# A change to a kernel

A Trainium2 kernel in Tile for eight cores. Each change is traced through the code before it is run; then its result is given, and at the end why.

## The inputs

From the reference program:

~~~python
kernel_name = 'mk_prb_d1_jaxref_r2_76ea37'
_drawn_inputs = setup_float32
def setup_float32(seed: int=0):
    np.random.seed(seed)
    _w = jnp.asarray
    def _L0_attn_setup():
        import jax, jax.numpy as jnp
        import numpy as np
        HEADS = 8
        KS = 4
        ST = 2
        key = jax.random.key(0)
        k1, k2, k3, k4 = jax.random.split(key, 4)
        B, L, C = (8, 1024, 512)
        s = C ** (-0.5)
        x = jax.random.normal(k1, (B, L, C), dtype=jnp.float32)
        w_qkv = jax.random.normal(k2, (C, 3 * C), dtype=jnp.float32) * s
        w_out = jax.random.normal(k3, (C, C), dtype=jnp.float32) * s
        b_out = jax.random.normal(k4, (C,), dtype=jnp.float32)
        return {'x': x, 'w_qkv': w_qkv, 'w_out': w_out, 'b_out': b_out}
    _L0_attn_in = _L0_attn_setup()
    def _L0_ffn_setup():
        import jax, jax.numpy as jnp
        import numpy as np
        BLOCK = 16
        _GRID = jnp.array([0.0, 0.5, 1.0, 1.5, 2.0, 3.0, 4.0, 6.0], dtype=jnp.float32)
        _MID = jnp.array([0.25, 0.75, 1.25, 1.75, 2.5, 3.5, 5.0], dtype=jnp.float32)
        def fp4_quant_dequant(x):
            shape = x.shape
            xb = x.reshape(shape[:-1] + (shape[-1] // BLOCK, BLOCK))
            scale = jnp.max(jnp.abs(xb), axis=-1, keepdims=True) / 6.0
            scale = jnp.maximum(scale, jnp.float32(1e-12))
            xn = xb / scale
            idx = jnp.searchsorted(_MID, jnp.abs(xn))
            q = _GRID[idx] * jnp.sign(xn) * scale
            return q.reshape(shape)
        def fp4_linear(x, w):
            xq = fp4_quant_dequant(x)
            wq = fp4_quant_dequant(w)
            return jnp.einsum('bsk,nk->bsn', xq, wq)
        key = jax.random.key(0)
        k1, k2, k3, k4 = jax.random.split(key, 4)
        H, I = (512, 1408)
        x = jax.random.normal(k1, (4, 2048, H), dtype=jnp.float32)
        w_gate = jax.random.normal(k2, (I, H), dtype=jnp.float32) * 0.02
        w_up = jax.random.normal(k3, (I, H), dtype=jnp.float32) * 0.02
        w_down = jax.random.normal(k4, (H, I), dtype=jnp.float32) * 0.02
        return {'x': x, 'w_gate': w_gate, 'w_up': w_up, 'w_down': w_down}
    _L0_ffn_in = _L0_ffn_setup()
    _d = {'L0_attn_x': _L0_attn_in['x'], 'L0_attn_w_qkv': _L0_attn_in['w_qkv'], 'L0_attn_w_out': _L0_attn_in['w_out'], 'L0_attn_b_out': _L0_attn_in['b_out'], 'L0_ffn_w_gate': _L0_ffn_in['w_gate'], 'L0_ffn_w_up': _L0_ffn_in['w_up'], 'L0_ffn_w_down': _L0_ffn_in['w_down']}
    _x0 = _d['L0_attn_x']
    _d['L0_attn_x'] = jax.random.normal(jax.random.fold_in(jax.random.key(0), 1), (8, 1024, 512), dtype=_x0.dtype)
    del _x0
    return _d
def setup_float32(seed=0):
    import zlib
    import numpy as np
    out = dict(_drawn_inputs(seed))
    spreads = {}
    factors = {}
    for name, (base, spread) in spreads.items():
        noise = np.random.default_rng([zlib.crc32(name.encode()), seed]).standard_normal(out[name].shape)
        drawn = base * np.exp(spread * noise) if base else spread * noise
        out[name] = jnp.asarray(drawn.astype(out[name].dtype))
    for name, factor in factors.items():
        out[name] = (out[name] * factor).astype(out[name].dtype)
    return out
def setup_inputs():
    return {k: jnp.asarray(v).astype(jnp.bfloat16) for k, v in setup_float32(0).items()}
~~~

## The kernel

This version passes the check below.

~~~python
import concourse.bass as bass
import concourse.tile as tile
from concourse import mybir
A = mybir.AluOpType
AF = mybir.ActivationFunctionType
AX = mybir.AxisListType
bf = mybir.dt.bfloat16
f32 = mybir.dt.float32
f16 = mybir.dt.float16
u16 = mybir.dt.uint16
_CORES = ("core_a", "core_b", "hbm")
SCALE = 512.0 ** -0.5
EPS = 1e-5
def input_shard_spec():
    return {
        "L0_attn_x": (_CORES, None, None),
        "L0_ffn_w_gate": (_CORES, None),
        "L0_ffn_w_up": (_CORES, None),
        "L0_ffn_w_down": (_CORES, None),
    }
def kernel(tc: tile.TileContext, ins: dict, outs: list) -> None:
    nc = tc.nc
    V, S, G, T = nc.vector, nc.scalar, nc.gpsimd, nc.tensor
    x = ins["L0_attn_x"].rearrange("b (t p) c -> p (b t) c", p=128)
    wqkv = ins["L0_attn_w_qkv"].rearrange("(k p) n -> p k n", p=128)
    wout = ins["L0_attn_w_out"].rearrange("(k p) n -> p k n", p=128)
    bout = ins["L0_attn_b_out"]
    wg, wu, wd = ins["L0_ffn_w_gate"], ins["L0_ffn_w_up"], ins["L0_ffn_w_down"]
    ov = outs[0].rearrange("b (t p) c -> p b t c", p=128)
    groups = [list(range(8))]
    with (
        tc.sbuf_pool(name="cst", bufs=1) as P,
        tc.sbuf_pool(name="wk", bufs=2) as WK,
        tc.psum_pool(name="ps", bufs=2) as PS,
    ):
        X = P.tile([128, 8, 512], bf, name="X")
        W = P.tile([128, 4, 1536], bf, name="W")
        WO = P.tile([128, 4, 512], bf, name="WO")
        WLQ = P.tile([128, 8192], bf, name="WLQ", tag="P64")
        WL, WQ = WLQ[:, 0:2240], WLQ[:, 2240:4480]
        y_w = WLQ[:, 4480:6720].bitcast(f16).rearrange("p (b e) -> p b e", e=16)
        bb = P.tile([128, 512], bf, name="bb")
        nc.sync.dma_start(out=X[:, 0, :], in_=x[:, 0, :])
        nc.sync.dma_start(out=WL[:, 0:512], in_=wg[0:128, :])
        nc.sync.dma_start(out=WL[0:48, 512:1024], in_=wg[128:176, :])
        nc.sync.dma_start(out=WL[48:128, 512:1024], in_=wu[0:80, :])
        nc.sync.dma_start(out=WL[0:96, 1024:1536], in_=wu[80:176, :])
        nc.sync.dma_start(out=WL[96:128, 1024:1536], in_=wu[0:32, :])
        nc.sync.dma_start(out=WL[0:64, 1536:2240], in_=wd[:, 0:704])
        nc.sync.dma_start(out=WL[64:128, 1536:2240], in_=wd[:, 704:1408])
        nc.sync.dma_start(out=X[:, 1, :], in_=x[:, 1, :])
        nc.sync.dma_start(out=W[:, :, 1024:1536], in_=wqkv[:, :, 1024:1536])
        for t in range(2, 8):
            nc.sync.dma_start(out=X[:, t, :], in_=x[:, t, :])
        nc.sync.dma_start(out=W[:, :, 0:1024], in_=wqkv[:, :, 0:1024])
        nc.sync.dma_start(out=bb[:], in_=bout[:].partition_broadcast(128))
        nc.sync.dma_start(out=WO[:], in_=wout)
        ident = P.tile([128, 128], bf, name="ident")
        G.memset(ident[:], 0.0)
        G.affine_select(out=ident[:], in_=ident[:], pattern=[[-1, 128]], compare_op=A.not_equal,
                        fill=1.0, base=0, channel_multiplier=1)
        eps = P.tile([128, 1], f32, name="eps")
        V.memset(eps[:], EPS)
        hot = P.tile([128, 32], f32, name="hot")
        G.memset(hot[:], 1.0)
        G.affine_select(out=hot[:], in_=hot[:], pattern=[[-4, 32]], compare_op=A.is_ge,
                        fill=0.0, base=0, channel_multiplier=1)
        G.affine_select(out=hot[:], in_=hot[:], pattern=[[4, 32]], compare_op=A.is_ge,
                        fill=0.0, base=3, channel_multiplier=-1)
        hot8 = P.tile([128, 8], f32, name="hot8")
        V.tensor_reduce(out=hot8[:], in_=hot[:].rearrange("p (c g) -> p g c", g=8), axis=AX.X, op=A.add)
        hot16 = P.tile([128, 16], f32, name="hot16")
        V.tensor_reduce(out=hot16[:], in_=hot[:].rearrange("p (c g) -> p g c", g=16), axis=AX.X, op=A.add)
        mneg = P.tile([128, 64, 8], bf, name="mneg")
        V.tensor_scalar(out=mneg[:], in0=hot8[:].unsqueeze(1).to_broadcast([128, 64, 8]),
                        scalar1=1.0, scalar2=1e30, op0=A.subtract, op1=A.mult)
        m01 = P.tile([128, 16, 4], bf, name="m01")
        V.tensor_copy(out=m01[:], in_=hot16[:].unsqueeze(2).to_broadcast([128, 16, 4]))
        r4 = P.tile([128, 4, 32], f32, name="r4")
        G.memset(r4[:], 0.0)
        G.affine_select(out=r4[:], in_=r4[:], pattern=[[-1, 4], [-4, 32]], compare_op=A.not_equal,
                        fill=1.0, base=0, channel_multiplier=1)
        res = P.tile([128, 4], f32, name="res")
        V.tensor_reduce(out=res[:], in_=r4[:], axis=AX.X, op=A.add)
        wide = P.tile([128, 136], bf, name="wide")
        G.memset(wide[:], 0.0)
        G.affine_select(out=wide[:], in_=wide[:], pattern=[[-1, 136]], compare_op=A.not_equal,
                        fill=1.0, base=4, channel_multiplier=1)
        sel = P.tile([128, 4, 136], bf, name="sel")
        for j in range(4):
            V.tensor_scalar(out=sel[:, j, :], in0=wide[:], scalar1=res[:, j:j + 1], scalar2=None, op0=A.mult)
        def quant(dst, src, nb, tag):
            am = WK.tile([128, nb], f32, name="am", tag="am" + tag, bufs=1 if tag == "w" else 2)
            V.tensor_reduce(out=am[:], in_=src.rearrange("p (b e) -> p b e", e=16), axis=AX.X,
                            op=A.max, apply_absolute_value=True)
            b1 = 1 if tag == "w" else 2
            ti = WK.tile([128, nb], f32, name="ti", tag="ti" + tag, bufs=b1)
            V.tensor_scalar(out=ti[:], in0=am[:], scalar1=2.0 ** 14 / 6.0, scalar2=2.0 ** 14 * 1e-12,
                            op0=A.mult, op1=A.max)
            iv = WK.tile([128, nb], f32, name="iv", tag="iv" + tag, bufs=b1)
            V.reciprocal(out=iv[:], in_=ti[:])
            y = y_w if tag == "w" else WK.tile([128, nb, 16], f16, name="y", tag="y" + tag, bufs=b1)
            V.tensor_tensor(out=y[:], in0=src.rearrange("p (b e) -> p b e", e=16),
                            in1=iv[:].unsqueeze(2).to_broadcast([128, nb, 16]), op=A.mult)
            yb = y[:].rearrange("p b e -> p (b e)").bitcast(u16)
            V.tensor_scalar(out=yb, in0=yb, scalar1=255, scalar2=None, op0=A.add)
            V.tensor_scalar(out=yb, in0=yb, scalar1=0xFE00, scalar2=None, op0=A.bitwise_and)
            G.tensor_tensor(out=dst.rearrange("p (b e) -> p b e", e=16), in0=y[:],
                            in1=ti[:].unsqueeze(2).to_broadcast([128, nb, 16]), op=A.mult)
        xnT = P.tile([128, 4, 1024], bf, name="xnT")
        xqT = P.tile([128, 4, 1024], bf, name="xqT")
        def layernorm(t):
            st = WK.tile([128, 6], f32, name="st")
            V.bn_stats(out=st[:], in_=X[:, t, :])
            mv = WK.tile([128, 2], f32, name="mv")
            V.bn_aggr(out=mv[:], in_=st[:])
            sd = WK.tile([128, 1], f32, name="sd")
            S.activation(out=sd[:], in_=mv[:, 1:2], func=AF.Sqrt, bias=eps[:], scale=1.0)
            rs = WK.tile([128, 1], f32, name="rs")
            V.reciprocal(out=rs[:], in_=sd[:])
            xn = WK.tile([128, 512], bf, name="xn", bufs=8)
            V.tensor_scalar(out=xn[:], in0=X[:, t, :], scalar1=mv[:, 0:1], scalar2=rs[:],
                            op0=A.subtract, op1=A.mult)
            tp = PS.tile([128, 8, 128], bf, name="tp")
            for k in range(4):
                T.transpose(tp[:, k, :], xn[:, 128 * k:128 * k + 128], ident[:])
            S.copy(out=xnT[:, :, 128 * t:128 * t + 128], in_=tp[:, 0:4, :])
            return xn
        def xquant(t, xn):
            xq = WK.tile([128, 512], bf, name="xq")
            quant(xq[:], xn[:], 32, "x")
            tp = PS.tile([128, 8, 128], bf, name="tp")
            for k in range(4):
                T.transpose(tp[:, k, :], xq[:, 128 * k:128 * k + 128], ident[:])
            S.copy(out=xqT[:, :, 128 * t:128 * t + 128], in_=tp[:, 0:4, :])
        xns = {0: layernorm(0)}
        quant(WQ, WL, 140, "w")
        GUs = P.tile([128, 4, 352], bf, name="GUs")
        WDs = P.tile([128, 11, 64], bf, name="WDs")
        GU = P.tile([128, 8, 4, 352], bf, name="GU")
        WD = P.tile([128, 8, 11, 64], bf, name="WD")
        for rt in range(3):
            n = 128 if rt < 2 else 96
            tp = PS.tile([128, 8, 128], bf, name="tp")
            for k in range(4):
                T.transpose(tp[:, k, :], WQ[:, 512 * rt + 128 * k:512 * rt + 128 * k + 128], ident[:])
            V.tensor_copy(out=GUs[:, :, 128 * rt:128 * rt + n], in_=tp[:, 0:4, 0:n])
        tp = PS.tile([128, 8, 128], bf, name="tp")
        for m in range(5):
            T.transpose(tp[:, m, :], WQ[:, 1536 + 128 * m:1664 + 128 * m], ident[:])
        for hh in range(2):
            T.transpose(tp[64 * hh:64 * hh + 64, 5, 0:64], WQ[64 * hh:64 * hh + 64, 2176:2240],
                        ident[64 * hh:64 * hh + 64, 64 * hh:64 * hh + 64])
        V.tensor_copy(out=WDs[:, 0:10, :].rearrange("p (h m) f -> p h m f", h=2),
                      in_=tp[:, 0:5, :].rearrange("p m (h f) -> p h m f", h=2))
        V.tensor_copy(out=WDs[:, 10, :], in_=tp[:, 5, 0:64])
        for dst, src, pat in ((GU, GUs, "R p k f -> S p R k f"), (WD, WDs, "R p k f -> S p R k f")):
            with tc.collective(replica_groups=groups, shared_outs=[dst[:]], sems=1) as cc:
                inc = cc.remote_dma_broadcast_einops(dst[:], src[:], remote_sem=cc.sems[0], repeat=pat)
                cc.wait_inc(cc.sems[0], inc, acquire=[dst[:]])
        xb = P.tile([128, 8, 512], f32, name="xb")
        cnt = P.tile([128, 3], f32, name="cnt")
        G.memset(cnt[:], 2.0)
        G.memset(cnt[0:2, 0:1], 1.0)
        G.affine_select(out=cnt[:, 2:3], in_=cnt[:, 2:3], pattern=[[0, 1]], compare_op=A.is_ge,
                        fill=1.0, base=125, channel_multiplier=-1)
        bc = P.tile([128, 3, 512], bf, name="bc")
        for c in range(3):
            G.tensor_scalar(out=bc[:, c, :], in0=bb[:], scalar1=cnt[:, c:c + 1], scalar2=1.0,
                            op0=A.mult, op1=A.mult)
        for t in range(8):
            c = 0 if t == 0 else 2 if t == 7 else 1
            G.tensor_tensor(out=xb[:, t, :], in0=X[:, t, :], in1=bc[:, c, :], op=A.add)
        QK = P.tile([128, 2, 4, 1032], bf, name="QK", tag="QK")
        VE = P.tile([128, 8, 512], bf, name="VE")
        VO = P.tile([128, 8, 512], bf, name="VO")
        G.memset(QK[:, :, :, 1024:1032], 0.0)
        G.memset(VO[96:128, 7, :], 0.0)
        for t in range(1, 8):
            xns[t] = layernorm(t)
        for u in range(4):
            pr = PS.tile([128, 2, 512], f32, name="pr")
            for a in range(2):
                t = 2 * u + a
                for k in range(4):
                    T.matmul(pr[:, a, :], lhsT=xnT[:, k, 128 * t:128 * t + 128], rhs=W[:, k, 1024:1536],
                             start=k == 0, stop=k == 3)
            S.copy(out=VE[:, 2 * u:2 * u + 2, :], in_=pr[:])
        nc.sync.dma_start(out=VO[0:126, :, :], in_=VE[2:128, :, :])
        nc.sync.dma_start(out=VO[126:128, 0:7, :], in_=VE[0:2, 1:8, :])
        for hf in range(2):
            for hp in range(4):
                pr = PS.tile([128, 2, 512], f32, name="pr")
                for a in range(2):
                    for k in range(4):
                        T.matmul(pr[:, a, :], lhsT=W[:, k, 512 * a + 128 * hp:512 * a + 128 * hp + 128],
                                 rhs=xnT[:, k, 512 * hf:512 * hf + 512], start=k == 0, stop=k == 3)
                S.copy(out=QK[:, :, hp, 512 * hf:512 * hf + 512], in_=pr[:])
        for t in range(8):
            xquant(t, xns[t])
        oT = P.tile([128, 4, 1024], bf, name="oT")
        P64 = P.tile([128, 2, 64, 16, 4], bf, name="P64", tag="P64")
        for hf in range(2):
            Sc = WK.tile([128, 64, 4], f32, name="Sc")
            for ps in range(2):
                pr = PS.tile([128, 2, 512], f32, name="pr")
                for hb in range(2):
                    T.matmul(pr[:, hb, :], lhsT=ident[:], rhs=mneg[:].rearrange("p a b -> p (a b)"),
                             start=True, stop=False, skip_group_check=True)
                for tl in range(4):
                    for hp in range(4):
                        for hb in range(2):
                            for b in range(4):
                                t0 = 512 * hf + 128 * tl + 32 * b + 2 * ps
                                c0 = (tl * 4 + hp) * 32
                                T.matmul(
                                    pr[32 * b:32 * b + 32, hb, c0:c0 + 32].rearrange("p (i g) -> p i g", i=4),
                                    lhsT=QK[64 * hb:64 * hb + 64, 0, hp, t0:t0 + 32],
                                    rhs=QK[64 * hb:64 * hb + 64, 1, hp, t0:t0 + 32].rearrange("p (g i) -> p i g", i=4),
                                    start=False, stop=True, skip_group_check=True)
                V.tensor_reduce(out=Sc[:, 32 * ps:32 * ps + 32, :].rearrange("p t i -> p (t i)"),
                                in_=pr[:].rearrange("p h (n g) -> p (h n) g", g=8), axis=AX.X, op=A.max)
            mx = WK.tile([128, 64], f32, name="mx")
            V.tensor_reduce(out=mx[:], in_=Sc[:], axis=AX.X, op=A.max)
            V.tensor_tensor(out=Sc[:], in0=Sc[:], in1=mx[:].unsqueeze(2).to_broadcast([128, 64, 4]), op=A.subtract)
            Ex = WK.tile([128, 64, 4], f32, name="Ex")
            S.activation(out=Ex[:], in_=Sc[:], func=AF.Exp, scale=SCALE)
            sm = WK.tile([128, 64], f32, name="sm")
            V.tensor_reduce(out=sm[:], in_=Ex[:], axis=AX.X, op=A.add)
            V.reciprocal(out=sm[:], in_=sm[:])
            Pc = WK.tile([128, 4, 64], bf, name="Pc")
            V.tensor_tensor(out=Pc[:].rearrange("p i t -> p t i"), in0=Ex[:],
                            in1=sm[:].unsqueeze(2).to_broadcast([128, 64, 4]), op=A.mult)
            pt = PS.tile([128, 512], f32, name="acc")
            ptv = pt[:, 0:256].rearrange("p (t j) -> p t j", j=4)
            for j in range(4):
                for i in range(4):
                    o = 4 - (i - j)
                    T.matmul(ptv[:, :, j], lhsT=sel[:, j, o:o + 128], rhs=Pc[:, i, :],
                             start=i == 0, stop=i == 3)
            PTb = WK.tile([128, 64, 4], bf, name="PTb")
            V.tensor_copy(out=PTb[:], in_=ptv)
            V.tensor_tensor(out=P64[:, hf, :, :, :],
                            in0=PTb[:].unsqueeze(2).to_broadcast([128, 64, 16, 4]),
                            in1=m01[:].unsqueeze(1).to_broadcast([128, 64, 16, 4]), op=A.mult)
        for ps in range(2):
            vt = VE if ps == 0 else VO
            for tp2 in range(4):
                pr = PS.tile([128, 2, 512], f32, name="pr")
                for tl2 in range(2):
                    t = 2 * tp2 + tl2
                    hf, tl = t // 4, t % 4
                    for hp in range(4):
                        for hb in range(2):
                            for r in range(2):
                                c0 = (tl2 * 4 + hp) * 64
                                ti = ((ps * 2 + hb) * 4 + tl) * 4 + hp
                                T.matmul(pr[64 * hb:64 * hb + 64, r, c0:c0 + 64],
                                         lhsT=vt[64 * r:64 * r + 64, t, 128 * hp + 64 * hb:128 * hp + 64 * hb + 64],
                                         rhs=P64[64 * r:64 * r + 64, hf, ti, :, :].rearrange("p g j -> p (g j)"),
                                         start=True, stop=True, skip_group_check=True)
                for tl2 in range(2):
                    t = 2 * tp2 + tl2
                    src = pr[:, :, 256 * tl2:256 * tl2 + 256].rearrange("p r (h q) -> p h r q", h=4)
                    if ps == 0:
                        S.copy(out=oT[:, :, 128 * t:128 * t + 128].rearrange("p h (r q) -> p h r q", r=2), in_=src)
                    elif t < 7:
                        d = oT[:, :, 128 * t + 2:128 * t + 130].rearrange("p h (r q) -> p h r q", r=2)
                        V.tensor_tensor(out=d, in0=src, in1=d, op=A.add)
                    else:
                        for r, n in ((0, 64), (1, 60)):
                            d = oT[:, :, 898 + 64 * r:898 + 64 * r + n]
                            V.tensor_tensor(out=d, in0=src[:, :, r, 0:n], in1=d, op=A.add)
        EV = P.tile([128, 2, 8, 512], bf, name="EV", tag="QK")
        for t in range(8):
            tok = slice(128 * t, 128 * t + 128)
            h = WK.tile([128, 1408], bf, name="h")
            for c in range(4):
                pr = PS.tile([128, 2, 512], f32, name="pr")
                for k in range(4):
                    for a in range(2):
                        T.matmul(pr[:, a, 0:352].rearrange("p (r f) -> p r f", r=2),
                                 lhsT=xqT[:, k, tok], rhs=GU[:, 2 * c:2 * c + 2, k, 176 * a:176 * a + 176],
                                 start=k == 0, stop=k == 3)
                s = WK.tile([128, 352], bf, name="s")
                S.activation(out=s[:], in_=pr[:, 0, 0:352], func=AF.Silu)
                V.tensor_tensor(out=h[:, 352 * c:352 * c + 352], in0=pr[:, 1, 0:352], in1=s[:], op=A.mult)
            hq = h
            quant(hq[:], h[:], 88, "h")
            hT = WK.tile([128, 11, 128], bf, name="hT")
            hq2 = hq[:].rearrange("p (h f) -> p h f", h=2)
            for part in (range(0, 6), range(6, 11)):
                tp = PS.tile([128, 8, 128], bf, name="tp")
                for n, ch in enumerate(part):
                    if ch < 10:
                        T.transpose(tp[:, n, :], hq2[:, ch // 5, 128 * (ch % 5):128 * (ch % 5) + 128], ident[:])
                    else:
                        for hh in range(2):
                            T.transpose(tp[64 * hh:64 * hh + 64, n, :], hq2[:, hh, 640:704], ident[:])
                if part[0] == 0:
                    V.tensor_copy(out=hT[:, 0:6, :], in_=tp[:, 0:6, :])
                else:
                    S.copy(out=hT[:, 6:11, :], in_=tp[:, 0:5, :])
            acc = PS.tile([128, 512], f32, name="acc")
            for hp in range(4):
                T.matmul(acc[:], lhsT=oT[:, hp, tok], rhs=WO[:, hp, :], start=hp == 0, stop=False)
            for ch in range(11):
                T.matmul(acc[:].rearrange("p (r f) -> p r f", r=8), lhsT=hT[:, ch, :], rhs=WD[:, :, ch, :],
                         start=False, stop=ch == 10)
            ot = WK.tile([128, 512], bf, name="ot")
            V.tensor_tensor(out=ot[:], in0=acc[:], in1=xb[:, t, :], op=A.add)
            ev = EV[:, t % 2, :, :]
            with tc.collective(replica_groups=groups, shared_outs=[ev], sems=1) as cc:
                inc = cc.remote_dma_broadcast_einops(ev, ot[:], remote_sem=cc.sems[0], repeat="R p f -> S p R f")
                cc.wait_inc(cc.sems[0], inc, acquire=[ev])
            nc.sync.dma_start(out=ov[:, :, t, :], in_=ev)
~~~

## The check

Each version is built for the chip and then run in the instruction-level simulator with its race detector on. The run must end, and the outputs must be finite and agree with the reference within bounds. A version can fail by a data race, a semaphore race, a deadlock, NaN or inf, wrong values, a read of memory that it has not written, or a refusal by the build. The simulator fills memory that was never written with NaN and refuses most reads of bytes that still belong to an earlier tile. Tile gives a tile its slot at its first write; tiles of one tag take their slots in the order in which the code first writes them, while other ready work may be reordered; a deadlock over slots is found when the kernel is built. The race detector takes semaphore waits and drains, with what follows from them, as order. Queue order serves between TensorE's matmuls and transposes, except in the row-tile case below; on another engine it does not order a compute instruction's write after an earlier compute instruction's read, whatever the distance. It also counts as data races, when nothing orders them, two engines on one PSUM bank and 32-partition quadrant, reads included; two matmuls from different row tiles of one tiling mode into one bank and quadrant; and two Pool instructions in which different Q7 cores both read or both write the same 16 partitions, the cores being counted from each operand's start partition. A wait on an engine's compute instruction covers its earlier compute instructions. Most reads of SBUF or PSUM bytes last written under another tensor's name are refused, padding included.

## Change 1, to the kernel above

~~~diff
--- before.py
+++ after.py
@@ -38,21 +38,21 @@
         WO = P.tile([128, 4, 512], bf, name="WO")
         WLQ = P.tile([128, 8192], bf, name="WLQ", tag="P64")
         WL, WQ = WLQ[:, 0:2240], WLQ[:, 2240:4480]
-        y_w = WLQ[:, 4480:6720].bitcast(f16).rearrange("p (b e) -> p b e", e=16)
+        y_w = WLQ[:, 4480:6720].bitcast(f16)
         bb = P.tile([128, 512], bf, name="bb")
-        nc.sync.dma_start(out=X[:, 0, :], in_=x[:, 0, :])
+        for t in range(3):
+            nc.sync.dma_start(out=X[:, t, :], in_=x[:, t, :])
+        nc.sync.dma_start(out=W[:, :, 1024:1536], in_=wqkv[:, :, 1024:1536])
+        for t in range(3, 8):
+            nc.sync.dma_start(out=X[:, t, :], in_=x[:, t, :])
         nc.sync.dma_start(out=WL[:, 0:512], in_=wg[0:128, :])
         nc.sync.dma_start(out=WL[0:48, 512:1024], in_=wg[128:176, :])
         nc.sync.dma_start(out=WL[48:128, 512:1024], in_=wu[0:80, :])
         nc.sync.dma_start(out=WL[0:96, 1024:1536], in_=wu[80:176, :])
         nc.sync.dma_start(out=WL[96:128, 1024:1536], in_=wu[0:32, :])
+        nc.sync.dma_start(out=W[:, :, 0:1024], in_=wqkv[:, :, 0:1024])
         nc.sync.dma_start(out=WL[0:64, 1536:2240], in_=wd[:, 0:704])
         nc.sync.dma_start(out=WL[64:128, 1536:2240], in_=wd[:, 704:1408])
-        nc.sync.dma_start(out=X[:, 1, :], in_=x[:, 1, :])
-        nc.sync.dma_start(out=W[:, :, 1024:1536], in_=wqkv[:, :, 1024:1536])
-        for t in range(2, 8):
-            nc.sync.dma_start(out=X[:, t, :], in_=x[:, t, :])
-        nc.sync.dma_start(out=W[:, :, 0:1024], in_=wqkv[:, :, 0:1024])
         nc.sync.dma_start(out=bb[:], in_=bout[:].partition_broadcast(128))
         nc.sync.dma_start(out=WO[:], in_=wout)
         ident = P.tile([128, 128], bf, name="ident")
@@ -89,96 +89,57 @@
         sel = P.tile([128, 4, 136], bf, name="sel")
         for j in range(4):
             V.tensor_scalar(out=sel[:, j, :], in0=wide[:], scalar1=res[:, j:j + 1], scalar2=None, op0=A.mult)
-        def quant(dst, src, nb, tag):
-            am = WK.tile([128, nb], f32, name="am", tag="am" + tag, bufs=1 if tag == "w" else 2)
+        def quant(dst, src, y, nb, tag):
+            b1 = 1 if tag == "w" else 2
+            am = WK.tile([128, nb], f32, name="am", tag="am" + tag, bufs=b1)
             V.tensor_reduce(out=am[:], in_=src.rearrange("p (b e) -> p b e", e=16), axis=AX.X,
                             op=A.max, apply_absolute_value=True)
-            b1 = 1 if tag == "w" else 2
             ti = WK.tile([128, nb], f32, name="ti", tag="ti" + tag, bufs=b1)
             V.tensor_scalar(out=ti[:], in0=am[:], scalar1=2.0 ** 14 / 6.0, scalar2=2.0 ** 14 * 1e-12,
                             op0=A.mult, op1=A.max)
             iv = WK.tile([128, nb], f32, name="iv", tag="iv" + tag, bufs=b1)
             V.reciprocal(out=iv[:], in_=ti[:])
-            y = y_w if tag == "w" else WK.tile([128, nb, 16], f16, name="y", tag="y" + tag, bufs=b1)
-            V.tensor_tensor(out=y[:], in0=src.rearrange("p (b e) -> p b e", e=16),
+            V.tensor_tensor(out=y.rearrange("p (b e) -> p b e", e=16), in0=src.rearrange("p (b e) -> p b e", e=16),
                             in1=iv[:].unsqueeze(2).to_broadcast([128, nb, 16]), op=A.mult)
-            yb = y[:].rearrange("p b e -> p (b e)").bitcast(u16)
+            yb = y.bitcast(u16)
             V.tensor_scalar(out=yb, in0=yb, scalar1=255, scalar2=None, op0=A.add)
             V.tensor_scalar(out=yb, in0=yb, scalar1=0xFE00, scalar2=None, op0=A.bitwise_and)
-            G.tensor_tensor(out=dst.rearrange("p (b e) -> p b e", e=16), in0=y[:],
+            G.tensor_tensor(out=dst.rearrange("p (b e) -> p b e", e=16), in0=y.rearrange("p (b e) -> p b e", e=16),
                             in1=ti[:].unsqueeze(2).to_broadcast([128, nb, 16]), op=A.mult)
         xnT = P.tile([128, 4, 1024], bf, name="xnT")
         xqT = P.tile([128, 4, 1024], bf, name="xqT")
-        def layernorm(t):
+        QK = P.tile([128, 2, 4, 1032], bf, name="QK", tag="QK")
+        VE = P.tile([128, 8, 512], bf, name="VE")
+        VO = P.tile([128, 8, 512], bf, name="VO")
+        G.memset(QK[:, :, :, 1024:1032], 0.0)
+        G.memset(VO[96:128, 7, :], 0.0)
+        GUs = P.tile([128, 4, 352], bf, name="GUs")
+        WDs = P.tile([128, 11, 64], bf, name="WDs")
+        GU = P.tile([128, 8, 4, 352], bf, name="GU")
+        WD = P.tile([128, 8, 11, 64], bf, name="WD")
+        oT = P.tile([128, 4, 1024], bf, name="oT")
+        xns, xqs, hs, mvs = {}, {}, {}, {}
+        def ln(t):
             st = WK.tile([128, 6], f32, name="st")
             V.bn_stats(out=st[:], in_=X[:, t, :])
             mv = WK.tile([128, 2], f32, name="mv")
             V.bn_aggr(out=mv[:], in_=st[:])
             sd = WK.tile([128, 1], f32, name="sd")
             S.activation(out=sd[:], in_=mv[:, 1:2], func=AF.Sqrt, bias=eps[:], scale=1.0)
+            mvs[t] = mv, sd
+        def ln2(t):
+            mv, sd = mvs[t]
             rs = WK.tile([128, 1], f32, name="rs")
             V.reciprocal(out=rs[:], in_=sd[:])
-            xn = WK.tile([128, 512], bf, name="xn", bufs=8)
-            V.tensor_scalar(out=xn[:], in0=X[:, t, :], scalar1=mv[:, 0:1], scalar2=rs[:],
+            xns[t] = WK.tile([128, 512], bf, name="xn", bufs=8)
+            V.tensor_scalar(out=xns[t][:], in0=X[:, t, :], scalar1=mv[:, 0:1], scalar2=rs[:],
                             op0=A.subtract, op1=A.mult)
+        def tx(src, dst, t):
             tp = PS.tile([128, 8, 128], bf, name="tp")
             for k in range(4):
-                T.transpose(tp[:, k, :], xn[:, 128 * k:128 * k + 128], ident[:])
-            S.copy(out=xnT[:, :, 128 * t:128 * t + 128], in_=tp[:, 0:4, :])
-            return xn
-        def xquant(t, xn):
-            xq = WK.tile([128, 512], bf, name="xq")
-            quant(xq[:], xn[:], 32, "x")
-            tp = PS.tile([128, 8, 128], bf, name="tp")
-            for k in range(4):
-                T.transpose(tp[:, k, :], xq[:, 128 * k:128 * k + 128], ident[:])
-            S.copy(out=xqT[:, :, 128 * t:128 * t + 128], in_=tp[:, 0:4, :])
-        xns = {0: layernorm(0)}
-        quant(WQ, WL, 140, "w")
-        GUs = P.tile([128, 4, 352], bf, name="GUs")
-        WDs = P.tile([128, 11, 64], bf, name="WDs")
-        GU = P.tile([128, 8, 4, 352], bf, name="GU")
-        WD = P.tile([128, 8, 11, 64], bf, name="WD")
-        for rt in range(3):
-            n = 128 if rt < 2 else 96
-            tp = PS.tile([128, 8, 128], bf, name="tp")
-            for k in range(4):
-                T.transpose(tp[:, k, :], WQ[:, 512 * rt + 128 * k:512 * rt + 128 * k + 128], ident[:])
-            V.tensor_copy(out=GUs[:, :, 128 * rt:128 * rt + n], in_=tp[:, 0:4, 0:n])
-        tp = PS.tile([128, 8, 128], bf, name="tp")
-        for m in range(5):
-            T.transpose(tp[:, m, :], WQ[:, 1536 + 128 * m:1664 + 128 * m], ident[:])
-        for hh in range(2):
-            T.transpose(tp[64 * hh:64 * hh + 64, 5, 0:64], WQ[64 * hh:64 * hh + 64, 2176:2240],
-                        ident[64 * hh:64 * hh + 64, 64 * hh:64 * hh + 64])
-        V.tensor_copy(out=WDs[:, 0:10, :].rearrange("p (h m) f -> p h m f", h=2),
-                      in_=tp[:, 0:5, :].rearrange("p m (h f) -> p h m f", h=2))
-        V.tensor_copy(out=WDs[:, 10, :], in_=tp[:, 5, 0:64])
-        for dst, src, pat in ((GU, GUs, "R p k f -> S p R k f"), (WD, WDs, "R p k f -> S p R k f")):
-            with tc.collective(replica_groups=groups, shared_outs=[dst[:]], sems=1) as cc:
-                inc = cc.remote_dma_broadcast_einops(dst[:], src[:], remote_sem=cc.sems[0], repeat=pat)
-                cc.wait_inc(cc.sems[0], inc, acquire=[dst[:]])
-        xb = P.tile([128, 8, 512], f32, name="xb")
-        cnt = P.tile([128, 3], f32, name="cnt")
-        G.memset(cnt[:], 2.0)
-        G.memset(cnt[0:2, 0:1], 1.0)
-        G.affine_select(out=cnt[:, 2:3], in_=cnt[:, 2:3], pattern=[[0, 1]], compare_op=A.is_ge,
-                        fill=1.0, base=125, channel_multiplier=-1)
-        bc = P.tile([128, 3, 512], bf, name="bc")
-        for c in range(3):
-            G.tensor_scalar(out=bc[:, c, :], in0=bb[:], scalar1=cnt[:, c:c + 1], scalar2=1.0,
-                            op0=A.mult, op1=A.mult)
-        for t in range(8):
-            c = 0 if t == 0 else 2 if t == 7 else 1
-            G.tensor_tensor(out=xb[:, t, :], in0=X[:, t, :], in1=bc[:, c, :], op=A.add)
-        QK = P.tile([128, 2, 4, 1032], bf, name="QK", tag="QK")
-        VE = P.tile([128, 8, 512], bf, name="VE")
-        VO = P.tile([128, 8, 512], bf, name="VO")
-        G.memset(QK[:, :, :, 1024:1032], 0.0)
-        G.memset(VO[96:128, 7, :], 0.0)
-        for t in range(1, 8):
-            xns[t] = layernorm(t)
-        for u in range(4):
+                T.transpose(tp[:, k, :], src[:, 128 * k:128 * k + 128], ident[:])
+            S.copy(out=dst[:, :, 128 * t:128 * t + 128], in_=tp[:, 0:4, :])
+        def vmm(u):
             pr = PS.tile([128, 2, 512], f32, name="pr")
             for a in range(2):
                 t = 2 * u + a
@@ -186,22 +147,56 @@
                     T.matmul(pr[:, a, :], lhsT=xnT[:, k, 128 * t:128 * t + 128], rhs=W[:, k, 1024:1536],
                              start=k == 0, stop=k == 3)
             S.copy(out=VE[:, 2 * u:2 * u + 2, :], in_=pr[:])
-        nc.sync.dma_start(out=VO[0:126, :, :], in_=VE[2:128, :, :])
-        nc.sync.dma_start(out=VO[126:128, 0:7, :], in_=VE[0:2, 1:8, :])
-        for hf in range(2):
-            for hp in range(4):
-                pr = PS.tile([128, 2, 512], f32, name="pr")
-                for a in range(2):
-                    for k in range(4):
-                        T.matmul(pr[:, a, :], lhsT=W[:, k, 512 * a + 128 * hp:512 * a + 128 * hp + 128],
-                                 rhs=xnT[:, k, 512 * hf:512 * hf + 512], start=k == 0, stop=k == 3)
-                S.copy(out=QK[:, :, hp, 512 * hf:512 * hf + 512], in_=pr[:])
-        for t in range(8):
-            xquant(t, xns[t])
-        oT = P.tile([128, 4, 1024], bf, name="oT")
-        P64 = P.tile([128, 2, 64, 16, 4], bf, name="P64", tag="P64")
-        for hf in range(2):
-            Sc = WK.tile([128, 64, 4], f32, name="Sc")
+        def qkmm(hf, hp):
+            pr = PS.tile([128, 2, 512], f32, name="pr")
+            for a in range(2):
+                for k in range(4):
+                    T.matmul(pr[:, a, :], lhsT=W[:, k, 512 * a + 128 * hp:512 * a + 128 * hp + 128],
+                             rhs=xnT[:, k, 512 * hf:512 * hf + 512], start=k == 0, stop=k == 3)
+            S.copy(out=QK[:, :, hp, 512 * hf:512 * hf + 512], in_=pr[:])
+        def gather(dst, src):
+            with tc.collective(replica_groups=groups, shared_outs=[dst], sems=1) as cc:
+                inc = cc.remote_dma_broadcast_einops(dst, src, remote_sem=cc.sems[0], repeat="R p k f -> S p R k f")
+                cc.wait_inc(cc.sems[0], inc, acquire=[dst])
+        def wt_gu():
+            for rt in range(3):
+                n = 128 if rt < 2 else 96
+                tp = PS.tile([128, 8, 128], bf, name="tp")
+                for k in range(4):
+                    T.transpose(tp[:, k, :], WQ[:, 512 * rt + 128 * k:512 * rt + 128 * k + 128], ident[:])
+                S.copy(out=GUs[:, :, 128 * rt:128 * rt + n], in_=tp[:, 0:4, 0:n])
+            gather(GU[:], GUs[:])
+        def wt_d():
+            tp = PS.tile([128, 8, 128], bf, name="tp")
+            for m in range(5):
+                T.transpose(tp[:, m, :], WQ[:, 1536 + 128 * m:1664 + 128 * m], ident[:])
+            for hh in range(2):
+                T.transpose(tp[64 * hh:64 * hh + 64, 5, 0:64], WQ[64 * hh:64 * hh + 64, 2176:2240],
+                            ident[64 * hh:64 * hh + 64, 64 * hh:64 * hh + 64])
+            S.copy(out=WDs[:, 0:10, :].rearrange("p (h m) f -> p h m f", h=2),
+                   in_=tp[:, 0:5, :].rearrange("p m (h f) -> p h m f", h=2))
+            S.copy(out=WDs[:, 10, :], in_=tp[:, 5, 0:64])
+            gather(WD[:], WDs[:])
+        def xquant(t):
+            xqs[t] = WK.tile([128, 512], bf, name="xq", bufs=3)
+            y = WK.tile([128, 512], f16, name="y", tag="yx", bufs=3)
+            quant(xqs[t][:], xns[t][:], y[:], 32, "x")
+        def xb_all():
+            cnt = P.tile([128, 3], f32, name="cnt")
+            G.memset(cnt[:], 2.0)
+            G.memset(cnt[0:2, 0:1], 1.0)
+            G.affine_select(out=cnt[:, 2:3], in_=cnt[:, 2:3], pattern=[[0, 1]], compare_op=A.is_ge,
+                            fill=1.0, base=125, channel_multiplier=-1)
+            bc = P.tile([128, 3, 512], bf, name="bc")
+            for c in range(3):
+                G.tensor_scalar(out=bc[:, c, :], in0=bb[:], scalar1=cnt[:, c:c + 1], scalar2=1.0,
+                                op0=A.mult, op1=A.mult)
+            for t in range(8):
+                c = 0 if t == 0 else 2 if t == 7 else 1
+                G.tensor_tensor(out=xb[:, t, :], in0=X[:, t, :], in1=bc[:, c, :], op=A.add)
+        Scs, Pcs = {}, {}
+        def scores(hf):
+            Scs[hf] = WK.tile([128, 64, 4], f32, name="Sc")
             for ps in range(2):
                 pr = PS.tile([128, 2, 512], f32, name="pr")
                 for hb in range(2):
@@ -218,19 +213,25 @@
                                     lhsT=QK[64 * hb:64 * hb + 64, 0, hp, t0:t0 + 32],
                                     rhs=QK[64 * hb:64 * hb + 64, 1, hp, t0:t0 + 32].rearrange("p (g i) -> p i g", i=4),
                                     start=False, stop=True, skip_group_check=True)
-                V.tensor_reduce(out=Sc[:, 32 * ps:32 * ps + 32, :].rearrange("p t i -> p (t i)"),
+                V.tensor_reduce(out=Scs[hf][:, 32 * ps:32 * ps + 32, :].rearrange("p t i -> p (t i)"),
                                 in_=pr[:].rearrange("p h (n g) -> p (h n) g", g=8), axis=AX.X, op=A.max)
+        def softmax(hf):
+            Sc = Scs[hf]
             mx = WK.tile([128, 64], f32, name="mx")
             V.tensor_reduce(out=mx[:], in_=Sc[:], axis=AX.X, op=A.max)
             V.tensor_tensor(out=Sc[:], in0=Sc[:], in1=mx[:].unsqueeze(2).to_broadcast([128, 64, 4]), op=A.subtract)
             Ex = WK.tile([128, 64, 4], f32, name="Ex")
             S.activation(out=Ex[:], in_=Sc[:], func=AF.Exp, scale=SCALE)
+            return Ex
+        def softmax2(hf, Ex):
             sm = WK.tile([128, 64], f32, name="sm")
             V.tensor_reduce(out=sm[:], in_=Ex[:], axis=AX.X, op=A.add)
             V.reciprocal(out=sm[:], in_=sm[:])
-            Pc = WK.tile([128, 4, 64], bf, name="Pc")
-            V.tensor_tensor(out=Pc[:].rearrange("p i t -> p t i"), in0=Ex[:],
+            Pcs[hf] = WK.tile([128, 4, 64], bf, name="Pc")
+            V.tensor_tensor(out=Pcs[hf][:].rearrange("p i t -> p t i"), in0=Ex[:],
                             in1=sm[:].unsqueeze(2).to_broadcast([128, 64, 4]), op=A.mult)
+        def expand(hf):
+            Pc = Pcs[hf]
             pt = PS.tile([128, 512], f32, name="acc")
             ptv = pt[:, 0:256].rearrange("p (t j) -> p t j", j=4)
             for j in range(4):
@@ -239,54 +240,56 @@
                     T.matmul(ptv[:, :, j], lhsT=sel[:, j, o:o + 128], rhs=Pc[:, i, :],
                              start=i == 0, stop=i == 3)
             PTb = WK.tile([128, 64, 4], bf, name="PTb")
-            V.tensor_copy(out=PTb[:], in_=ptv)
+            S.copy(out=PTb[:], in_=ptv)
             V.tensor_tensor(out=P64[:, hf, :, :, :],
                             in0=PTb[:].unsqueeze(2).to_broadcast([128, 64, 16, 4]),
                             in1=m01[:].unsqueeze(1).to_broadcast([128, 64, 16, 4]), op=A.mult)
-        for ps in range(2):
+        def av(ps, tp2):
             vt = VE if ps == 0 else VO
-            for tp2 in range(4):
-                pr = PS.tile([128, 2, 512], f32, name="pr")
-                for tl2 in range(2):
-                    t = 2 * tp2 + tl2
-                    hf, tl = t // 4, t % 4
-                    for hp in range(4):
-                        for hb in range(2):
-                            for r in range(2):
-                                c0 = (tl2 * 4 + hp) * 64
-                                ti = ((ps * 2 + hb) * 4 + tl) * 4 + hp
-                                T.matmul(pr[64 * hb:64 * hb + 64, r, c0:c0 + 64],
-                                         lhsT=vt[64 * r:64 * r + 64, t, 128 * hp + 64 * hb:128 * hp + 64 * hb + 64],
-                                         rhs=P64[64 * r:64 * r + 64, hf, ti, :, :].rearrange("p g j -> p (g j)"),
-                                         start=True, stop=True, skip_group_check=True)
-                for tl2 in range(2):
-                    t = 2 * tp2 + tl2
-                    src = pr[:, :, 256 * tl2:256 * tl2 + 256].rearrange("p r (h q) -> p h r q", h=4)
-                    if ps == 0:
-                        S.copy(out=oT[:, :, 128 * t:128 * t + 128].rearrange("p h (r q) -> p h r q", r=2), in_=src)
-                    elif t < 7:
-                        d = oT[:, :, 128 * t + 2:128 * t + 130].rearrange("p h (r q) -> p h r q", r=2)
-                        V.tensor_tensor(out=d, in0=src, in1=d, op=A.add)
-                    else:
-                        for r, n in ((0, 64), (1, 60)):
-                            d = oT[:, :, 898 + 64 * r:898 + 64 * r + n]
-                            V.tensor_tensor(out=d, in0=src[:, :, r, 0:n], in1=d, op=A.add)
-        EV = P.tile([128, 2, 8, 512], bf, name="EV", tag="QK")
-        for t in range(8):
+            pr = PS.tile([128, 2, 512], f32, name="pr")
+            for tl2 in range(2):
+                t = 2 * tp2 + tl2
+                hf, tl = t // 4, t % 4
+                for hp in range(4):
+                    for hb in range(2):
+                        for r in range(2):
+                            c0 = (tl2 * 4 + hp) * 64
+                            ti = ((ps * 2 + hb) * 4 + tl) * 4 + hp
+                            T.matmul(pr[64 * hb:64 * hb + 64, r, c0:c0 + 64],
+                                     lhsT=vt[64 * r:64 * r + 64, t, 128 * hp + 64 * hb:128 * hp + 64 * hb + 64],
+                                     rhs=P64[64 * r:64 * r + 64, hf, ti, :, :].rearrange("p g j -> p (g j)"),
+                                     start=True, stop=True, skip_group_check=True)
+            for tl2 in range(2):
+                t = 2 * tp2 + tl2
+                src = pr[:, :, 256 * tl2:256 * tl2 + 256].rearrange("p r (h q) -> p h r q", h=4)
+                if ps == 0:
+                    S.copy(out=oT[:, :, 128 * t:128 * t + 128].rearrange("p h (r q) -> p h r q", r=2), in_=src)
+                elif t < 7:
+                    d = oT[:, :, 128 * t + 2:128 * t + 130].rearrange("p h (r q) -> p h r q", r=2)
+                    V.tensor_tensor(out=d, in0=src, in1=d, op=A.add)
+                else:
+                    for r, n in ((0, 64), (1, 60)):
+                        d = oT[:, :, 898 + 64 * r:898 + 64 * r + n]
+                        V.tensor_tensor(out=d, in0=src[:, :, r, 0:n], in1=d, op=A.add)
+        def gu(t, c):
             tok = slice(128 * t, 128 * t + 128)
-            h = WK.tile([128, 1408], bf, name="h")
-            for c in range(4):
-                pr = PS.tile([128, 2, 512], f32, name="pr")
-                for k in range(4):
-                    for a in range(2):
-                        T.matmul(pr[:, a, 0:352].rearrange("p (r f) -> p r f", r=2),
-                                 lhsT=xqT[:, k, tok], rhs=GU[:, 2 * c:2 * c + 2, k, 176 * a:176 * a + 176],
-                                 start=k == 0, stop=k == 3)
-                s = WK.tile([128, 352], bf, name="s")
-                S.activation(out=s[:], in_=pr[:, 0, 0:352], func=AF.Silu)
-                V.tensor_tensor(out=h[:, 352 * c:352 * c + 352], in0=pr[:, 1, 0:352], in1=s[:], op=A.mult)
-            hq = h
-            quant(hq[:], h[:], 88, "h")
+            if c == 0:
+                hs[t] = WK.tile([128, 1408], bf, name="h", bufs=3)
+            pr = PS.tile([128, 2, 512], f32, name="pr")
+            for k in range(4):
+                for a in range(2):
+                    T.matmul(pr[:, a, 0:352].rearrange("p (r f) -> p r f", r=2),
+                             lhsT=xqT[:, k, tok], rhs=GU[:, 2 * c:2 * c + 2, k, 176 * a:176 * a + 176],
+                             start=k == 0, stop=k == 3)
+            s = WK.tile([128, 352], bf, name="s")
+            S.activation(out=s[:], in_=pr[:, 0, 0:352], func=AF.Silu)
+            V.tensor_tensor(out=hs[t][:, 352 * c:352 * c + 352], in0=pr[:, 1, 0:352], in1=s[:], op=A.mult)
+        def hquant(t):
+            y = WK.tile([128, 1408], f16, name="y", tag="yh")
+            quant(hs[t][:], hs[t][:], y[:], 88, "h")
+        def down(t):
+            tok = slice(128 * t, 128 * t + 128)
+            hq = hs[t]
             hT = WK.tile([128, 11, 128], bf, name="hT")
             hq2 = hq[:].rearrange("p (h f) -> p h f", h=2)
             for part in (range(0, 6), range(6, 11)):
@@ -297,20 +300,91 @@
                     else:
                         for hh in range(2):
                             T.transpose(tp[64 * hh:64 * hh + 64, n, :], hq2[:, hh, 640:704], ident[:])
-                if part[0] == 0:
-                    V.tensor_copy(out=hT[:, 0:6, :], in_=tp[:, 0:6, :])
-                else:
-                    S.copy(out=hT[:, 6:11, :], in_=tp[:, 0:5, :])
-            acc = PS.tile([128, 512], f32, name="acc")
-            for hp in range(4):
-                T.matmul(acc[:], lhsT=oT[:, hp, tok], rhs=WO[:, hp, :], start=hp == 0, stop=False)
-            for ch in range(11):
-                T.matmul(acc[:].rearrange("p (r f) -> p r f", r=8), lhsT=hT[:, ch, :], rhs=WD[:, :, ch, :],
-                         start=False, stop=ch == 10)
+                S.copy(out=hT[:, part[0]:part[-1] + 1, :], in_=tp[:, 0:len(part), :])
+            nh = 2 if t == 7 else 1
+            n = 512 // nh
             ot = WK.tile([128, 512], bf, name="ot")
-            V.tensor_tensor(out=ot[:], in0=acc[:], in1=xb[:, t, :], op=A.add)
-            ev = EV[:, t % 2, :, :]
-            with tc.collective(replica_groups=groups, shared_outs=[ev], sems=1) as cc:
-                inc = cc.remote_dma_broadcast_einops(ev, ot[:], remote_sem=cc.sems[0], repeat="R p f -> S p R f")
-                cc.wait_inc(cc.sems[0], inc, acquire=[ev])
-            nc.sync.dma_start(out=ov[:, :, t, :], in_=ev)
+            for q in range(nh):
+                cs = slice(n * q, n * q + n)
+                acc = PS.tile([128, 512], f32, name="acc")
+                for hp in range(4):
+                    T.matmul(acc[:, 0:n], lhsT=oT[:, hp, tok], rhs=WO[:, hp, cs], start=hp == 0, stop=False)
+                for ch in range(11):
+                    T.matmul(acc[:, 0:n].rearrange("p (r f) -> p r f", f=64), lhsT=hT[:, ch, :],
+                             rhs=WD[:, n // 64 * q:n // 64 * q + n // 64, ch, :], start=False, stop=ch == 10)
+                V.tensor_tensor(out=ot[:, cs], in0=acc[:, 0:n], in1=xb[:, t, cs], op=A.add)
+                ev = EV[:, t % 2, :, cs]
+                with tc.collective(replica_groups=groups, shared_outs=[ev], sems=1) as cc:
+                    inc = cc.remote_dma_broadcast_einops(ev, ot[:, cs], remote_sem=cc.sems[0],
+                                                         repeat="R p f -> S p R f")
+                    cc.wait_inc(cc.sems[0], inc, acquire=[ev])
+                nc.sync.dma_start(out=ov[:, :, t, cs], in_=ev)
+        E = mybir.EngineType
+        with tc.manual_schedule(engines={E.PE, E.Activation, E.DVE, E.Pool, E.SP}):
+            ln(0)
+            for t in range(8):
+                if t < 7:
+                    ln(t + 1)
+                ln2(t)
+                tx(xns[t], xnT, t)
+                if t == 3:
+                    vmm(0)
+                if t >= 5:
+                    vmm(t - 4)
+            nc.sync.dma_start(out=VO[0:126, :, :], in_=VE[2:128, :, :])
+            nc.sync.dma_start(out=VO[126:128, 0:7, :], in_=VE[0:2, 1:8, :])
+            qkmm(0, 0)
+            quant(WQ[:, 0:1536], WL[:, 0:1536], y_w[:, 0:1536], 96, "w")
+            qkmm(0, 1)
+            wt_gu()
+            quant(WQ[:, 1536:2240], WL[:, 1536:2240], y_w[:, 1536:2240], 44, "v")
+            xquant(0)
+            xquant(1)
+            qkmm(0, 2)
+            wt_d()
+            qkmm(0, 3)
+            tx(xqs[0], xqT, 0)
+            xquant(2)
+            qkmm(1, 0)
+            tx(xqs[1], xqT, 1)
+            xquant(3)
+            qkmm(1, 1)
+            qkmm(1, 2)
+            tx(xqs[2], xqT, 2)
+            qkmm(1, 3)
+            tx(xqs[3], xqT, 3)
+            xb = P.tile([128, 8, 512], f32, name="xb")
+            P64 = P.tile([128, 2, 64, 16, 4], bf, name="P64", tag="P64")
+            scores(0)
+            scores(1)
+            e0 = softmax(0)
+            e1 = softmax(1)
+            gu(0, 0)
+            softmax2(0, e0)
+            gu(0, 1)
+            softmax2(1, e1)
+            expand(0)
+            gu(0, 2)
+            expand(1)
+            gu(0, 3)
+            hquant(0)
+            for c in range(4):
+                gu(1, c)
+            for tp2 in range(4):
+                av(0, tp2)
+                av(1, tp2)
+            hquant(1)
+            xquant(4)
+            tx(xqs[4], xqT, 4)
+            xb_all()
+            EV = P.tile([128, 2, 8, 512], bf, name="EV", tag="QK")
+            for t in range(2, 8):
+                for c in range(4):
+                    gu(t, c)
+                hquant(t)
+                if t < 5:
+                    xquant(t + 3)
+                    tx(xqs[t + 3], xqT, t + 3)
+                down(t - 2)
+            down(6)
+            down(7)
~~~

### Trace

1. Hunks, in order.
 - Loads: `y_w` becomes a flat `[128, 2240]` f16 view of WLQ; DMA order on SP changes.
 - `quant` takes `y` as an argument; tags am/ti/iv get suffixes w, v, x, h.
 - QK, VE, VO, GUs, WDs, GU, WD, oT and two Pool memsets move earlier.
 - `layernorm` splits into `ln`, `ln2`, `tx`; `xq` and `yx` get 3 buffers.
 - `vmm`, `qkmm`, `gather`, `wt_gu`, `wt_d`, `xb_all`, `scores`, `softmax`, `softmax2`, `expand`, `av`, `gu`, `hquant`, `down` become functions; several PSUM copies move from V to S; `h` gets 3 buffers.
 - `down(7)` does its output in two halves of 256 columns.
 - The body runs inside `tc.manual_schedule` over five engines; `av(0, tp2)` and `av(1, tp2)` now alternate.

2. Loads and `y_w`. Each WL, X and W range is still written once by a DMA. `y_w[:, 0:1536]` and `y_w[:, 1536:2240]` are 96 and 44 blocks of 16, matching nb = 96 and 44. Both are written by `V.tensor_tensor` before the two u16 operations and the Pool product read them. WQ columns 0:1536 come from the first quant and feed `wt_gu`; 1536:2240 come from the second and feed `wt_d`, called after it. This closes.

3. Space, because buffers grow. Rounded to 32 bytes per partition, the cst pool is:
 - X, W, WO, WLQ, bb: 8192 + 12288 + 4096 + 16384 + 1024 = 41984.
 - ident, eps, masks, r4, res, wide, sel: about 3584, giving 45568.
 - xnT, xqT: 16384, giving 61952. QK/EV: 16512, giving 78464. VE, VO: 16384, giving 94848.
 - GUs, WDs, GU, WD: 2816 + 1408 + 22528 + 11264, giving 132864.
 - oT 8192, xb 16384, cnt 32, bc 3072, giving 160544.
 The wk pool is: am/ti/iv 5184; yx 3072; yh 5632; st, mv, sd, rs 256; xn 8192; xq 3072; Sc 2048; mx 512; Ex 2048; sm 512; Pc and PTb 2048; h 8448; s 1408; hT 5632; ot 2048. That is 50112. The total is 210656 bytes. The Trainium skill's SBUF page gives about 208 KiB usable, 212992 bytes. It fits by some 2.3 KB. PSUM is pr 2x2, tp 2x1, acc 2x1 = 8 banks, full but legal.

4. Rotation in the manual order. `ln(t+1)` precedes `ln2(t)`: two mv and sd tiles are live and there are two slots; `ln(t+2)` comes after `ln2(t)`. xqs: 0, 1 and 2 are live, then `tx(xqs[0])` comes before `xquant(3)`. hs: `gu(2,*)` takes slot 2 while hs[0] and hs[1] live, `down(0)` follows, then `gu(3, 0)` takes slot 0. Each release lies earlier in program order, so an in-order engine does not wait on something behind it.

5. Does P64 or EV take a slot too early? P64 is first written in `expand(0)`, after `wt_d` has read the last of WLQ. EV is first written in `down(0)`, after both `scores` calls have read QK. Both shared tags close.

6. `vmm(u)` needs xnT tiles 2u and 2u+1: `vmm(0)` at t = 3, `vmm(1)` at t = 5 (tiles 2, 3), `vmm(3)` at t = 7 after `tx(xns[7], xnT, 7)`. `scores(0)` reads QK to column 514 for ps = 1, and all eight `qkmm` calls precede it. Columns 1024:1032 have the memset. This closes.

7. PSUM sharing in `gu`: S reads `pr[:, 0, ...]`, V reads `pr[:, 1, ...]`, separate banks. In `av`, r selects both row half and bank, so the two row tiles write different banks. `wt_d` puts hh = 0 and 1 in different quadrants and S alone reads that tile. No bank conflict is seen.

8. `down(7)`: n = 256, rhs `WD[:, 4q:4q+4, ch, :]` gives 4 x 64 = 256 columns; the output view is `(r f)` with f = 64. The two acc tiles have separate slots, and ev is `EV[:, 1, :, cs]`. Shapes agree. All cores issue the collectives in the same order.

9. `av`, alternated. ps = 0 writes `oT[:, :, 128 * t:128 * t + 128]` by S.copy. ps = 1 reads and writes `d = oT[:, :, 128 * t + 2:128 * t + 130]`, in which the last two columns belong to tile t+1. In the original, all four ps = 0 trips ran before any ps = 1 trip. Now the order is `av(0,0)`, `av(1,0)`, `av(0,1)`, ...
 - `av(0,0)`: writes columns 0:128 and 128:256.
 - `av(1,0)`, t = 0: d is 2:130, all written. t = 1: d is 130:258. Columns 256 and 257 have no writer yet.
 - `av(0,1)`: t = 2 writes 256:384, after the read.
 Is there an earlier writer of oT? It is a fresh tile in the one-buffer cst pool with its own default tag, and no memset touches it. Only `av` writes it. So the `V.tensor_tensor(out=d, in0=src, in1=d, op=A.add)` for t = 1 reads four heads x two columns never written.

10. Can the schedule put `av(0,1)` first? The body is under `manual_schedule` naming PE, Activation and DVE, and the dependency as traced is the reverse: S.copy at t = 2 is a write after that V read and write of 256:258, so it has to come later. The read therefore meets unwritten bytes.

11. Later trips: `av(1,1)`, t = 3, d = 386:514 reads 512, 513 before `av(0,2)` writes them; `av(1,2)`, t = 5, d = 642:770 reads 768, 769 before `av(0,3)`. `av(1,3)`, t = 6, has d = 770:898, inside what is written; t = 7 covers 898:1022. So three boundaries fail. Even if a NaN there passed unremarked, the following S.copy overwrites the sum and loses the ps = 1 share of tokens 256, 257, 512, 513, 768 and 769; values would be wrong.

12. Remaining: `xb_all` runs before `down(0)` reads xb; `hquant` writes h in place through its own y. Nothing else is found.

13. Weighing. The fault in step 9 holds on every order that keeps the traced dependencies. The first symptom is a V read of oT columns 256:258 that nothing has written, which the simulator has filled with NaN; the lost sums come after. A report worded as NaN is the nearest alternative. The forecast is a read of never-written memory.

Verdict before the run: it reads memory that it has not written, or goes out of bounds (chance of passing: 3 in 100).

### Result

The version read memory that it had not written, or went out of bounds.

~~~text
concourse.bass_interp.WorkerFailure: Worker process crashed during simulation: 1 (exit code 1), 2 (exit code 1), 3 (exit code 1), 4 (exit code 1), 5 (exit code 1), 6 (exit code 1), 7 (exit code 1), 8 (exit code 1)
Worker 1 raised RuntimeError: Attempt to read data for sbuf tensor oT_174 (id: 31) accessed memory that's partially uninitialized
(The other workers' errors are in this exception's `raised`, and on stderr.)
~~~

## Trying a fix

Steps 9 and 11 already found this. The partially uninitialized `oT_174` is the `oT` of `d`: columns 256:258, 512:514 and 768:770 are read by `av(1, tp2)` before `av(0, tp2 + 1)` writes them. A repair has to put each `av(0, tp2 + 1)` first, still interleaved.

~~~diff
--- before.py
+++ after.py
@@ -373,5 +373,7 @@
             for tp2 in range(4):
                 av(0, tp2)
-                av(1, tp2)
+                if tp2 > 0:
+                    av(1, tp2 - 1)
+            av(1, 3)
             hquant(1)
             xquant(4)
~~~

The order becomes av(0,0), av(0,1), av(1,0), av(0,2), av(1,1), av(0,3), av(1,2), av(1,3). Each addition ends at most two columns into the tile pair just copied, and no later copy covers its sums. The count of `pr` tiles and all space stay the same. The risk is a fault in `down`, the half-width output or the collectives, which the stopped run may not have reached; none shows in the code. Chance of passing: 87 in 100.

The patched version passed the check.

The pass confirms that the two phases may overlap one tile pair apart; the patched version was not run on a chip. The patch cures the fault and gives up only the strict alternation. `av` could instead add the two overhanging columns separately, later, so a repair does not have to put the whole of each `av(0, tp2 + 1)` first, as the text before the patch says. One sentence of the forecast is false: "Each addition ends at most two columns into the tile pair just copied". `av(1, 3)` ends at column 1021, 254 columns into its pair.

## Why change 1 failed

The rule that decides it comes from the check: a version can fail by a read of memory that it has not written. It applies to `in1=d` too, although the instruction also writes `d`. `oT` has no memset, so its protection was order alone: the passing kernel wrote all four ps = 0 trips before any ps = 1 trip.

A chip would be harmed too, by the code: it would add to stale bytes, then the later copy would overwrite the sum, losing the ps = 1 share at the boundary columns (not run on a chip).

The trace in hindsight. Step 9 decided it, and step 11 found the other two boundaries correctly. Two statements are false. The first is in step 4: "xqs: 0, 1 and 2 are live, then `tx(xqs[0])` comes before `xquant(3)`". In the printed order `tx(xqs[0], xqT, 0)` already stands before `xquant(2)`, and `tx(xqs[1], xqT, 1)` before `xquant(3)`, so two xq tiles are pending at a time, not three; its conclusion stands. The second is step 9's "four heads x two columns": the second axis of `oT` is `hp`, which counts head pairs, and `hb` splits the partitions between the two heads of a pair, so the two unwritten columns are missing for all eight heads; the finding of step 9 stands. The space sum recounts to 210656 bytes. The result bears out step 10 and settles the doubt in step 13 whether the report would be worded as NaN: the read itself was refused. The patched version shows that the rest of the changed code, slot rotation and space included, meets the check.

To carry over. When a loop over phases is interleaved by tile, and the later phase accumulates at a shifted offset, check that its slice's overhang into the next tile has already been written by the earlier phase.
